# A change to a kernel

A Trainium2 kernel in raw Bass. Each change is traced through the code before it is run; then its result is given, and at the end why.

## The inputs

From the reference program:

~~~python
kernel_name = 'mk_seq_postln_d1_jaxref_r4_1cc643'
_drawn_inputs = setup_inputs
def setup_inputs(seed: int=0):
    np.random.seed(seed)
    _w = jnp.asarray
    def _L0_attn_setup():
        import jax, jax.numpy as jnp
        import numpy as np
        B, T, C = (4, 512, 256)
        H = 16
        D = C // H
        key = jax.random.key(seed)
        k1, k2, k3, k4, k5 = jax.random.split(key, 5)
        s = 0.02
        return {'x': jax.random.normal(k1, (B, T, C), dtype=jnp.float32), 'Wqkv': jax.random.normal(k2, (C, 3 * C), dtype=jnp.float32) * s, 'bqkv': jnp.zeros((3 * C,), dtype=jnp.float32), 'Wout': jax.random.normal(k3, (C, C), dtype=jnp.float32) * s, 'bout': jnp.zeros((C,), dtype=jnp.float32)}
    _L0_attn_in = _L0_attn_setup()
    def _L0_ffn_setup():
        import jax, jax.numpy as jnp
        import numpy as np
        D_IN, D_HID = (256, 1024)
        def _ternary(key, shape):
            return jax.random.randint(key, shape, -1, 2).astype(jnp.float32)
        def _tlin(x, w, s):
            return jnp.einsum('bsi,oi->bso', x, w) * s
        key = jax.random.key(seed)
        ks = jax.random.split(key, 12)
        inv = lambda fan: 1.0 / np.sqrt(fan).astype(np.float32)
        return {'x': jax.random.normal(ks[0], (4, 512, D_IN), dtype=jnp.float32), 'w1_w': _ternary(ks[1], (D_HID, D_IN)), 'w1_s': jax.random.uniform(ks[2], (D_HID,), dtype=jnp.float32) * inv(D_IN), 'w2_w': _ternary(ks[3], (D_HID, D_IN)), 'w2_s': jax.random.uniform(ks[4], (D_HID,), dtype=jnp.float32) * inv(D_IN), 'h1_w': _ternary(ks[5], (D_HID, D_HID)), 'h1_s': jax.random.uniform(ks[6], (D_HID,), dtype=jnp.float32) * inv(D_HID), 'h2_w': _ternary(ks[7], (D_HID, D_HID)), 'h2_s': jax.random.uniform(ks[8], (D_HID,), dtype=jnp.float32) * inv(D_HID), 'w3_w': _ternary(ks[9], (D_IN, D_HID)), 'w3_s': jax.random.uniform(ks[10], (D_IN,), dtype=jnp.float32) * inv(D_HID)}
    _L0_ffn_in = _L0_ffn_setup()
    _d = {'L0_attn_x': _L0_attn_in['x'], 'L0_attn_Wqkv': _L0_attn_in['Wqkv'], 'L0_attn_bqkv': _L0_attn_in['bqkv'], 'L0_attn_Wout': _L0_attn_in['Wout'], 'L0_attn_bout': _L0_attn_in['bout'], 'L0_ffn_w1_w': _L0_ffn_in['w1_w'], 'L0_ffn_w1_s': _L0_ffn_in['w1_s'], 'L0_ffn_w2_w': _L0_ffn_in['w2_w'], 'L0_ffn_w2_s': _L0_ffn_in['w2_s'], 'L0_ffn_h1_w': _L0_ffn_in['h1_w'], 'L0_ffn_h1_s': _L0_ffn_in['h1_s'], 'L0_ffn_h2_w': _L0_ffn_in['h2_w'], 'L0_ffn_h2_s': _L0_ffn_in['h2_s'], 'L0_ffn_w3_w': _L0_ffn_in['w3_w'], 'L0_ffn_w3_s': _L0_ffn_in['w3_s']}
    _x0 = _d['L0_attn_x']
    _d['L0_attn_x'] = jax.random.normal(jax.random.fold_in(jax.random.key(seed), 1), (16, 512, 256), dtype=_x0.dtype)
    del _x0
    return _d
def setup_inputs(seed=0):
    import zlib
    import numpy as np
    out = dict(_drawn_inputs(seed))
    spreads = {'L0_attn_bqkv': (0.0, 0.1), 'L0_attn_bout': (0.0, 0.1)}
    factors = {'L0_attn_Wqkv': 4.786,
     'L0_ffn_w1_w': 8.0,
     'L0_ffn_w1_s': 8.0,
     'L0_ffn_w2_w': 8.0,
     'L0_ffn_w2_s': 8.0,
     'L0_ffn_h1_w': 8.0,
     'L0_ffn_h1_s': 8.0,
     'L0_ffn_h2_w': 8.0,
     'L0_ffn_h2_s': 8.0,
     'L0_ffn_w3_w': 8.0,
     'L0_ffn_w3_s': 8.0}
    for name, (base, spread) in spreads.items():
        noise = np.random.default_rng([zlib.crc32(name.encode()), seed]).standard_normal(out[name].shape)
        drawn = base * np.exp(spread * noise) if base else spread * noise
        out[name] = jnp.asarray(drawn.astype(out[name].dtype))
    for name, factor in factors.items():
        out[name] = (out[name] * factor).astype(out[name].dtype)
    return out
~~~

## The kernel

This version passes the check below. Parts that the changes do not touch are left out, as marked.

~~~python
from contextlib import ExitStack
import numpy as np
import concourse.bass as bass
from concourse import mybir
F32 = mybir.dt.float32
F32R = mybir.dt.float32r
BF16 = mybir.dt.bfloat16
I32 = mybir.dt.int32
ACT = mybir.ActivationFunctionType
ALU = mybir.AluOpType
AX_X = mybir.AxisListType.X
P = 128
B, T, C = 16, 512, 256
H = 16
D = C // H
HID = 1024
SCALE = float(D) ** -0.5
EPS = 1e-5
NEG = -3.0e38
PIECE = 2048
LOW_BITS = 0xFFF
CB = C // P
KB = HID // P
TB = T // P
HALF = T // 2
G = 4
NG = H // G
PAIRS = G // 2
PARTS = 4
SROWS = PARTS * D
NM_ROWS = 2 * G
VW = D + 1
EXP_UNITS = [0, 4, 8, 10, 11]
MISC = 3
def plan_iteration():
    steps = []
# ... lines 37 to 132 stand in the diff
    return nc.alloc_sbuf_tensor_at(name, shape, dt, offset=base)
def build(nc, x, xT, w_qk, w_v, w_out, w_ffn, cols_in, b_out, s3, out):
    with ExitStack() as ctx:
        def sb(name, shape, dt=F32):
# ... lines 137 to 141 left out
        def dram(name, shape):
            return nc.dram_tensor(name, shape, F32, kind="Internal").ap()
# ... lines 144 to 147 left out
        W3 = sb("W3", [P, KB, C], F32R)
        FFN = (W1, W2, H1, H2, W3)
        Wqk = sb("Wqk", [P, CB, NG, P])
        Wv = sb("Wv", [P, CB, C])
        Wout = sb("Wout", [P, CB, C])
        Qs = sb("Qs", [P, 2, PAIRS, 2, T], F32R)
        Ks = sb("Ks", [P, 2, PAIRS, T], F32R)
# ... lines 155 to 157 left out
        th = over(nc, o_at, "th", [P, 2, HALF], F32)
# ... lines 159 to 161 left out
        Oc = sb("Oc", [P, CB, T])
        low_at = nc.sbuf_base
        Xhi = sb("Xhi", [P, KB, HALF], F32R)
        low = over(nc, low_at, "low_bits", [P, PIECE], I32)
        Xlo = sb("Xlo", [P, KB, HALF], F32R)
        Yhi = sb("Yhi", [P, KB, HALF], F32R)
        Ylo = sb("Ylo", [P, KB, HALF], F32R)
        x1Thi = sb("x1Thi", [P, CB, T], F32R)
        x1Tlo = sb("x1Tlo", [P, CB, T], F32R)
        full_h = sb("full_h", [P, HALF])
# ... lines 172 to 178 stand in the diff
        nm = sb("nm", [NM_ROWS, T], F32R)
        sel = over(nc, n_at, "sel", [4 * H, CB, P], F32R)
        mask = sb("mask", [P, T], BF16)
        ident = sb("ident", [P, P], F32R)
        b_tot = sb("b_tot", [P, C])
# ... lines 184 to 187 left out
        mx, mhl = sb("mx", [P, TB, G]), sb("mhl", [P, TB, 2 * G], F32R)
# ... lines 189 to 196 left out
        pS = psum("pS", [P, 2, T])
        pM = psum("pM", [P, 2, T])
        pO = psum("pO", [P, T])
        ring = psum("ring", [P, MISC, T])
# ... lines 201 to 207 left out
        qk_saved, nm_in, o_moved = map(sem, ("qk_saved", "nm_in", "o_moved"))
        stack_in = [sem("stack_in0"), sem("stack_in1")]
        den_in, rec_saved, rec_in, stored = map(sem, ("den_in", "rec_saved", "rec_in", "stored"))
        qk_ready, v_ready, e_ready, m_ready, pv_done = map(sem, ("qk_ready", "v_ready", "e_ready", "m_ready", "pv_done"))
        nt_ready, xt_ready, gu_ready, h_ready = map(sem, ("nt_ready", "xt_ready", "gu_ready", "h_ready"))
        f_ready, y_ready, r_ready = map(sem, ("f_ready", "y_ready", "r_ready"))
        qk_hi, exp_done, tanh_done, x_hi, h_full = map(sem, ("qk_hi", "exp_done", "tanh_done", "x_hi", "h_full"))
        o_out, nm_done, x1_hi, v_copied = map(sem, ("o_out", "nm_done", "x1_hi", "v_copied"))
        qk_lo, m_done, m_split, gated, ffn_full, h_lo = map(sem, ("qk_lo", "m_done", "m_split", "gated", "ffn_full", "h_lo"))
        x1_lo, rc_done, o_norm, ln1, ln2 = map(sem, ("x1_lo", "rc_done", "o_norm", "ln1", "ln2"))
        mask_done, x_lo, xr_ready, ln1_pow, ln2_pow = map(sem, ("mask_done", "x_lo", "xr_ready", "ln1_pow", "ln2_pow"))
# ... lines 219 to 223 left out
        SAVES = 16 * 5
        N_CONSTS = 10
        def need(eng, s, n):
            if not (isinstance(n, int) and n <= 0):
                eng.wait_ge(s, n)
        def held(eng):
            eng.sem_inc(passed, 1)
        def pipeline(eng, body):
            for i in (-1, 0, 1, 2):
                body(i, steps_of(i), i % 2)
            with nc.Fori(3, B - 2, 2, engines=bass.OrderedEngineSet([eng.engine]), hint_back_edge=True) as i:
                for n in range(2):
                    body(i + n, steps_of(None), (3 + n) % 2)
            for i in (B - 1, B, B + 1):
# ... lines 238 to 246 stand in the diff
        UNITS = NG * EXP_UNITS[-1]
        def u_of(kind, half, j):
            return (2 * half + (kind == "h2")) * KB + j
        def e_cols(kt):
            return T - kt * P
# ... lines 252 to 255 left out
        def _(sp):
# ... lines 257 to 263 left out
            sp.dma_start(Wout[:], w_out.rearrange("(c p) n -> p c n", p=P)).then_inc(params_in, 16)
# ... lines 265 to 349 left out
        def _(pool):
# ... lines 351 to 355 left out
            nc.gpsimd.memset(probs_a[2 * H:4 * H, 0, 0, 0:C], 0.0).then_inc(consts, 1)
# ... lines 357 to 361 left out
            nc.gpsimd.affine_select(out=eye, in_=eye, compare_op=ALU.not_equal, fill=1.0, base=0,
                                    pattern=[[-1, P]], channel_multiplier=1).then_inc(consts, 1)
            tri = mask[:, T - P:T]
            nc.gpsimd.affine_select(out=tri, in_=tri, compare_op=ALU.is_ge, fill=NEG, base=0,
                                    pattern=[[-1, P]], channel_multiplier=1).then_inc(consts, 1)
            for n in range(2):
                pool.wait_ge(consts, 8 + n)
                nc.gpsimd.affine_select(out=heads, in_=heads, compare_op=ALU.not_equal, fill=1.0, base=-n * H,
                                        pattern=[[-1, H], [0, D]], channel_multiplier=1).then_inc(consts, 1)
            def work(i, steps, odd):
# ... lines 372 to 389 stand in the diff
                            pool.wait_ge(setup_v, 4)
                        pool.wait_ge(x_in, (b + 1) * 16)
                        for t in range(TB):
                            row = xz[:, (odd + off) % 2, t]
                            add_b = nc.gpsimd.tensor_tensor(row, row, b_tot[:], ALU.add)
# ... lines 395 to 398 left out
                    elif kind == "ln2":
                        half, = a
                        pool.wait_ge(ln2, b * LN2 + 6 * half + 5)
# ... lines 402 to 404 left out
        def _(act):
            act.wait_ge(consts, 5)
            def work(i, steps, odd):
# ... lines 408 to 432 stand in the diff
                        need(act, nm_in, (b * NG + g) * 64)
                        nc.scalar.activation(nm[:], ring[0:NM_ROWS, BANKS[kind, off, a]], ACT.Copy).then_inc(nm_done, 1)
                    elif kind == "qk":
# ... lines 436 to 441 stand in the diff
                        kt, = a
                        act.wait_ge(v_ready, b * TB + kt + 1)
                        need(act, pv_done, b * (NG * TB))
                        if isinstance(b, int) and b == 0:
                            act.wait_ge(consts, N_CONSTS)
                        nc.scalar.activation(
                            Vo[:, kt, :, 0:D], ring[:, BANKS[kind, off, a], 0:C].rearrange("p (h d) -> p h d", d=D),
                            ACT.Copy).then_inc(v_copied, 1)
                    elif kind == "o_out":
                        g, = a
                        act.wait_ge(pv_done, b * (NG * TB) + (g + 1) * TB)
                        need(act, o_moved, (b * NG + g) * 80)
# ... lines 454 to 460 stand in the diff
                        act.wait_ge(xt_ready, b * CB + c + 1)
                        need(act, gu_ready, b * (2 * KB))
                        nc.scalar.activation(x1Thi[:, c], ring[:, BANKS[kind, off, a]], ACT.Copy).then_inc(x1_hi, 1)
                    elif kind == "gu":
# ... lines 465 to 471 stand in the diff
                        nc.scalar.activation(th[:, j % 2], ring[:, BANKS[kind, off, a], 0:HALF], ACT.Tanh,
                                             scale=s1_c[:, j:j + 1]).then_inc(tanh_done, 1)
                    elif kind == "ffn_hi":
# ... lines 475 to 481 stand in the diff
                        nc.scalar.activation(loaded, ones_c[0:1],
                                             ACT.Exp if name == "Exp" else ACT.Gelu).then_inc(tables, 1)
                    elif kind == "h_act":
                        kind, half, j = a
                        u = u_of(kind, half, j)
                        act.wait_ge(h_ready, b * 32 + u + 1)
                        need(act, h_lo, b * 32 + u)
                        src = ring[:, BANKS[kind, off, (half, j)], 0:HALF]
# ... lines 490 to 494 left out
                        nc.scalar.activation(full_h[:], src, ACT.Gelu, scale=sc).then_inc(h_full, 1)
            pipeline(act, work)
        @block.vector
        def _(dve):
            nc.vector.memset(Osb[0:G * D], 0.0).then_inc(osb_set, 1)
# ... lines 500 to 520 left out
            def weight_test():
                n, w, at = tests.pop(0)
                dve.wait_ge(weights_in[n], 16 * (w.shape[1] * w.shape[2] // PIECE))
                dve.wait_ge(setup_v, 5 + n_tests - len(tests) - 1)
# ... lines 525 to 527 left out
            def weight_bits():
# ... lines 529 to 533 left out
                nc.vector.tensor_copy(flag, pM[0:1, 0, 0:1]).then_inc(setup_v, 1)
            def work(i, steps, odd):
                if isinstance(i, int) and i == 1:
# ... lines 537 to 556 stand in the diff
                        top, rest = mhl[:, :, 0:G], mhl[:, :, G:2 * G]
                        nc.vector.tensor_scalar(top, mx[:], -1.0, None, ALU.mult).then_inc(m_split, 1)
                        dve.wait_ge(m_split, 2 * (b * NG + g) + 1)
                        nc.vector.scalar_tensor_tensor(out=rest, in0=mx[:], scalar=-1.0, in1=top.bitcast(F32),
                                                       op0=ALU.mult, op1=ALU.subtract).then_inc(m_split, 1)
                    elif kind == "qk":
                        g, = a
                        dve.wait_ge(qk_hi, b * NG + g + 1)
                        nc.vector.scalar_tensor_tensor(
                            out=c_lo[:], in0=ring[:, BANKS[kind, off, a]], scalar=bqk_c[:, g:g + 1],
                            in1=c_hi[:].bitcast(F32), op0=ALU.add, op1=ALU.subtract).then_inc(qk_lo, 1)
                    elif kind == "x1_turn":
                        c, = a
                        dve.wait_ge(x1_hi, b * CB + c + 1)
                        nc.vector.tensor_tensor(x1Tlo[:, c], ring[:, BANKS[kind, off, a]], x1Thi[:, c].bitcast(F32),
                                                ALU.subtract).then_inc(x1_lo, 1)
                    elif kind == "gu":
                        half, j = a
                        n = b * (2 * KB) + half * KB + j
                        gate, up = (ring[:, BANKS[kind, off, a], m * HALF:(m + 1) * HALF] for m in range(2))
                        dve.wait_ge(tanh_done, n + 1)
# ... lines 578 to 584 stand in the diff
                        layer, half, j = a
                        u = u_of(layer, half, j)
                        dve.wait_ge(h_full, b * 32 + u + 1)
                        hi, lo = (Yhi[:, j], Ylo[:, j]) if layer == "h1" else (Xhi[:, j], Xlo[:, j])
                        nc.vector.tensor_tensor(lo, full_h[:], hi.bitcast(F32), ALU.subtract).then_inc(h_lo, 1)
# ... lines 590 to 596 left out
                        nc.vector.tensor_tensor(rc[:, 1], dn[:], rc[:, 0].bitcast(F32), ALU.subtract).then_inc(rc_done, 1)
                    elif kind == "den_turn":
                        for m in range(CB):
# ... lines 600 to 612 stand in the diff
                            st = nc.vector.bn_stats(st1[:, t], xr[:, t])
                        st.then_inc(ln1, 1)
                    elif kind == "ln1_stats":
                        dve.wait_ge(ln1, b * LN1 + 4)
                        held(dve)
# ... lines 618 to 621 left out
                        nc.vector.tensor_scalar(rs1, mv1[:, :, 1], EPS, None, ALU.add).then_inc(ln1, 1)
                    elif kind == "ln1":
                        xr = xz[:, (odd + off) % 2]
                        dve.wait_ge(ln1_pow, b + 1)
                        for t in range(TB):
# ... lines 627 to 636 stand in the diff
                            scaled = nc.vector.tensor_tensor(f[:, t], f[:, t], s3b[:], ALU.mult)
                        scaled.then_inc(ln2, 1)
                        dve.wait_ge(ln2, at + 1)
                        nc.vector.tensor_tensor(two, f, two, ALU.add).then_inc(ln2, 1)
                    elif kind == "ln2_stats":
                        half, = a
                        at = b * LN2 + 6 * half
                        dve.wait_ge(ln2, at + 2)
                        for t in range(2):
                            st = nc.vector.bn_stats(st2[:, t], xz[:, (odd + off) % 2, 2 * half + t])
                        st.then_inc(ln2, 1)
                        dve.wait_ge(ln2, at + 3)
# ... lines 649 to 651 left out
                        mv.then_inc(ln2, 1)
                        dve.wait_ge(ln2, at + 4)
                        nc.vector.tensor_scalar(rs2, mv2[:, :, 1], EPS, None, ALU.add).then_inc(ln2, 1)
                    elif kind == "ln2":
# ... lines 656 to 661 left out
                        row.then_inc(ln2, 1)
            pipeline(dve, work)
        @block.tensor
        def _(pe):
            RELEASE = {
# ... lines 667 to 671 left out
                "ffn_out": lambda half: (ln2, LN2, 6 * half + 2),
                "y": lambda half: (ln1, LN1, 2 * half + 1),
                "x1_turn": lambda c: (x1_lo, CB, c + 1),
                "neg_max": lambda g: (nm_done, NG, g + 1),
# ... lines 676 to 683 stand in the diff
                        pe.wait_ge(s, (i + last_off) * per + nth)
                    taken[n] = (kind, off, a)
                    return ring[:, n]
                def parts(w, act):
                    return (w.bitcast(F32), act.bitcast(F32)) if general else (w, act)
# ... lines 689 to 722 stand in the diff
                        to = bank(kind, off, a)
                        for t in range(TB):
                            mm = nc.tensor.matmul(to[0:NM_ROWS, t * P:(t + 1) * P], mhl[:, t], ident[:],
                                                  start=True, stop=True)
                        mm.then_inc(nt_ready, 1)
                    elif kind == "pv":
                        g, kt = a
                        n = e_cols(kt)
                        if kt == 0:
                            if g == 0:
                                pe.wait_ge(v_copied, (b + 1) * TB)
                            need(pe, o_out, b * NG + g)
                        pe.wait_ge(mask_done, b * (NG * TB * PAIRS) + e_of(g, kt, PAIRS - 1) + 1)
# ... lines 736 to 741 left out
                        mm.then_inc(pv_done, 1)
                    elif kind == "qk":
# ... lines 744 to 748 left out
                        mm.then_inc(qk_ready, 1)
                    elif kind == "v":
                        kt, = a
                        to = bank(kind, off, a)
                        for c in range(CB):
                            mm = nc.tensor.matmul(to[:, 0:C], xTs[:, c, kt * P:(kt + 1) * P], Wv[:, c],
                                                  start=(c == 0), stop=(c == CB - 1))
                        mm.then_inc(v_ready, 1)
                    elif kind == "den_turn":
                        pe.wait_ge(rec_in, (b + 1) * 16)
                        for m in range(CB):
# ... lines 760 to 774 stand in the diff
                        to = bank(kind, off, a)
                        for t in range(TB):
                            mm = nc.tensor.transpose(to[:, t * P:(t + 1) * P], xz[:, (odd + off) % 2, t, c * P:(c + 1) * P], ident[:].bitcast(F32))
                        mm.then_inc(xt_ready, 1)
                    elif kind == "gu":
                        half, j = a
                        pe.wait_ge(x1_lo, (b + 1) * CB)
                        tok = slice(half * HALF, (half + 1) * HALF)
                        to = bank(kind, off, a)
                        for n, W in enumerate((W1, W2)):
                            for c in range(CB):
                                for X in (x1Thi, x1Tlo):
                                    w, x_part = parts(W[:, c, j * P:(j + 1) * P], X[:, c, tok])
                                    mm = nc.tensor.matmul(to[:, n * HALF:(n + 1) * HALF], w, x_part,
                                                          start=(c == 0 and X is x1Thi),
# ... lines 790 to 820 stand in the diff
                for i in (1, 2):
                    iteration(i, steps_of(i), i % 2, taken, general)
                with nc.Fori(3, B - 2, 2, engines=bass.OrderedEngineSet([pe.engine]), hint_back_edge=True) as i:
# ... lines 824 to 829 left out
            for c in range(CB):
                mm = nc.tensor.matmul(pM[:, 0, 0:C], th[:, c, 0:P], Wout[:, c], start=(c == 0), stop=(c == CB - 1))
            mm.then_inc(setup_t, 1)
# ... lines 833 to 872 left out
    args = {n: nc.dram_tensor(f"in_{n}", v.shape, F32, kind="ExternalInput").ap() for n, v in arrays.items()}
# ... lines 874 to 878 left out
~~~

## The check

Each version is built for the chip and then run in the instruction-level simulator with its race detector on. The run must end, and the outputs must be finite and agree with the reference within bounds. A version can fail by a data race, a semaphore race, a deadlock, NaN or inf, wrong values, a read of memory that it has not written, or a refusal by the build. The simulator fills memory that was never written with NaN and refuses most reads of bytes that still belong to an earlier tile.

## Change 1, to the kernel above

~~~diff
--- before.py
+++ after.py
@@ -37,96 +37,111 @@
     def add(kind, off, *args):
         steps.append((kind, off, args))
     def exps(g, between):
-        e = 0
-        for kt in range(TB):
-            for p in range(PAIRS):
-                add("exp", 0, g, kt, p)
-                steps.extend(between.get(e, []))
-                e += 1
-            if kt:
-                add("pv", 0, g, kt - 1)
+        for u in range(EXP_UNITS[-1]):
+            add("exp", 0, g, u)
+            steps.extend(between.get(u, []))
+            if u + 1 in EXP_UNITS[2:]:
+                add("pv", 0, g, EXP_UNITS.index(u + 1) - 2)
     def last_pv(g):
         add("pv", 0, g, TB - 1)
         add("o_out", 0, g)
         add("stack", 0 if g + 2 < NG else 1, (g + 2) % NG)
+    def unit(layer, off, half, j):
+        return [(layer, off, (half, j, 0)), (layer, off, (half, j, 1))]
     def hidden(layer, off, half, g, early, after):
         if not early:
             last_pv(g)
             steps.extend(after.get(-1, []))
         for j in range(early, KB):
-            add(layer, off, half, j)
+            steps.extend(unit(layer, off, half, j))
             waiting = [(layer, half, k) for k in range(early)] if j == early else []
-            for k, unit in enumerate(waiting):
-                steps.append(("h_act", off, unit))
+            for k, done in enumerate(waiting):
+                steps.append(("h_act", off, done))
                 if k == 0:
                     last_pv(g)
             if waiting:
                 steps.append(("h_rest", off, waiting.pop(0)))
             add("h_act", off, layer, half, j)
             steps.extend(after.get(j, []))
-            steps.extend(("h_rest", off, unit) for unit in waiting)
+            steps.extend(("h_rest", off, done) for done in waiting)
             add("h_rest", off, layer, half, j)
     def maxes(off, g):
-        return [("max", off, (g, t, p)) for t in reversed(range(TB)) for p in range(PAIRS)]
+        heads = [("max", off, (g, t, h)) for t in reversed(range(TB)) for h in range(G)]
+        return [heads[n:n + 2] for n in range(0, len(heads), 2)]
     def gated(off, half, at, others):
         between = {e: list(more) for e, more in others.items()}
         for e, n in at:
             between.setdefault(e, []).append(("gu", off, (half, n)))
             if n:
-                between.setdefault(e + (e == 6 and n == KB - 1), []).append(("ffn_hi", off, (half, n - 1)))
+                between.setdefault(e + (e == 8 and n == KB - 1), []).append(("ffn_hi", off, (half, n - 1)))
         return between
+    def neg(off, g):
+        return [("neg_split", off, (g,)), ("neg_max", off, (g,))]
     m = maxes(0, 1)
     add("table", 0, "Exp", 0)
-    exps(0, {0: [("y", -1, (0,)), m[0]], 1: [("y", -1, (1,))], 2: [("h2", -2, (1, 0))],
-             4: [m[1]], 5: [m[2]], 6: [("h2", -2, (1, 1))], 7: [("ln1_stats", -1, ()), m[3]]})
+    exps(0, {1: [("y", -1, (0, 0)), ("y", -1, (0, 1))] + m[0], 3: [("y", -1, (1, 0)), ("y", -1, (1, 1))],
+             5: unit("h2", -2, 1, 0), 8: m[1], 9: m[2], 10: unit("h2", -2, 1, 1) + [("ln1_stats", -1, ())] + m[3]})
     add("table", 0, "Gelu", 1)
-    hidden("h2", -2, 1, 0, 2, {2: [m[4]], 3: [m[5]], 4: [m[6]], 5: [m[7]], 6: [("neg_max", 0, (1,))]})
+    hidden("h2", -2, 1, 0, 2, {2: m[4], 3: m[5], 4: m[6], 5: m[7], 6: neg(0, 1)})
     add("table", 0, "Exp", 2)
-    add("ffn_out", -2, 1)
+    add("ffn_out", -2, 1, 0)
+    add("ffn_out", -2, 1, 1)
     m = maxes(0, 2)
     add("ln1", -1)
-    exps(1, gated(-1, 0, [(4, 0), (4, 1), (5, 2), (5, 3), (6, 4), (6, 5), (7, 6), (7, 7)],
-                  {0: [("qk", 0, (3,)), ("load_xT", 1, ()), m[0]], 1: [("x1_turn", -1, (0,))],
-                   2: [("x1_turn", -1, (1,))], 3: [m[1]], 5: [m[2]]}))
-    steps.append(m[3])
+    exps(1, gated(-1, 0, [(8, 0), (8, 1), (9, 2), (9, 3), (9, 4), (9, 5), (10, 6), (10, 7)],
+                  {1: [("qk", 0, (3,)), ("load_xT", 1, ())] + m[0], 3: [("x1_turn", -1, (0,))],
+                   5: [("x1_turn", -1, (1,))], 7: m[1], 9: m[2]}))
+    steps.extend(m[3])
     add("ffn_hi", -1, 0, KB - 1)
     add("table", 0, "Gelu", 3)
-    hidden("h1", -1, 0, 1, 0, {0: [m[4]], 1: [m[5]], 2: [m[6]], 3: [m[7]],
-                               4: [("neg_max", 0, (2,))], 5: [("ln2_stats", -2, (1,))], 6: [("ln2", -2, (1,))]})
+    hidden("h1", -1, 0, 1, 0, {0: m[4], 1: m[5], 2: m[6], 3: m[7],
+                               4: neg(0, 2), 5: [("ln2_stats", -2, (1,))], 6: [("ln2", -2, (1,))]})
     m = maxes(0, 3)
     add("table", 0, "Exp", 4)
     add("qk", 1, 0)
-    exps(2, {0: [("h2", -1, (0, 0))], 1: [m[0]], 2: [("h2", -1, (0, 1))], 3: [m[1]], 4: [m[2]], 6: [m[3]]})
+    exps(2, {1: unit("h2", -1, 0, 0), 3: m[0], 5: unit("h2", -1, 0, 1), 7: m[1], 8: m[2], 9: m[3]})
     add("table", 0, "Gelu", 5)
-    hidden("h2", -1, 0, 2, 2, {2: [m[4], ("load_x", 0, ())], 3: [m[5]], 4: [m[6]], 5: [m[7]], 6: [("neg_max", 0, (3,))]})
+    hidden("h2", -1, 0, 2, 2, {2: m[4] + [("load_x", 0, ())], 3: m[5], 4: m[6], 5: m[7], 6: neg(0, 3)})
     add("table", 0, "Exp", 6)
     add("qk", 1, 1)
-    add("ffn_out", -1, 0)
+    add("ffn_out", -1, 0, 0)
+    add("ffn_out", -1, 0, 1)
     m = maxes(1, 0)
     add("gu", -1, 1, 0)
-    exps(3, gated(-1, 1, [(0, 1), (1, 2), (2, 3), (3, 4), (4, 5), (5, 6), (6, 7)],
-                  {1: [m[0]]}))
-    steps.append(m[1])
+    exps(3, gated(-1, 1, [(1, 1), (3, 2), (5, 3), (7, 4), (8, 5), (9, 6), (9, 7)], {3: m[0]}))
+    steps.extend(m[1])
     add("ffn_hi", -1, 1, KB - 1)
     add("table", 0, "Gelu", 7)
-    hidden("h1", -1, 1, 3, 0, {-1: [("v", 1, (0,)), m[2]], 0: [m[3], ("v", 1, (1,)), ("den", 0, ())],
-                               1: [m[4], ("v", 1, (2,))], 2: [m[5], ("v", 1, (3,))], 3: [m[6], ("rec_save", 0, ())],
-                               4: [m[7], ("rec_load", 0, ())], 5: [("neg_max", 1, (0,)), ("qk", 1, (2,))],
+    hidden("h1", -1, 1, 3, 0, {-1: [("v", 1, (0,))] + m[2], 0: m[3] + [("v", 1, (1,)), ("den", 0, ())],
+                               1: m[4] + [("v", 1, (2,))], 2: m[5] + [("v", 1, (3,))], 3: m[6] + [("rec_save", 0, ())],
+                               4: m[7] + [("rec_load", 0, ())], 5: neg(1, 0) + [("qk", 1, (2,))],
                                6: [("ln2_stats", -1, (0,)), ("den_turn", 0, ())], 7: [("ln2", -1, (0,))]})
     return steps
 STEPS = plan_iteration()
-BANKED = [s for s in STEPS if s[0] in
-          ("qk", "v", "gu", "h1", "h2", "ffn_out", "y", "x1_turn", "neg_max")]
+PARTED = {"h1": 2, "h2": 2, "ffn_out": 1, "y": 1}
+def bank_of(kind, off, args):
+    return (kind, off, args[:PARTED[kind]]) if kind in PARTED else (kind, off, args)
 def ring_banks():
     at, banks = 0, {}
     for kind, off, args in STEPS:
-        n = 2 if kind == "den_turn" else 1 if (kind, off, args) in BANKED else 0
-        for m in range(n):
-            key = (kind, off, args + (m,)) if kind == "den_turn" else (kind, off, args)
-            banks[key] = at % MISC
-            at += 1
+        if kind == "den_turn":
+            keys = [(kind, off, (m,)) for m in range(CB)]
+        elif kind in ("qk", "v", "gu", "x1_turn", "neg_max") or kind in PARTED:
+            keys = [bank_of(kind, off, args)]
+        else:
+            keys = []
+        for key in keys:
+            if key not in banks:
+                banks[key] = at % MISC
+                at += 1
     return banks
 BANKS = ring_banks()
+def qk_before(half):
+    first = next(n for n, s in enumerate(STEPS) if s[0] == "gu" and s[2][0] == half)
+    return sum(s[0] == "qk" for s in STEPS[:first]) - sum(s[0] == "qk" and s[1] == 0 for s in STEPS)
+def gated_before(g):
+    at = next(n for n, s in enumerate(STEPS) if s[0] == "qk" and s[2] == (g,))
+    return sum(s[0] == "ffn_hi" for s in STEPS[:at])
 def steps_of(i):
     return [s for s in STEPS if i is None or 0 <= i + s[1] < B]
 def over(nc, base, name, shape, dt):
@@ -172,7 +187,9 @@
         xz = sb("xz", [P, 2, TB, C])
         probs_a = sb("probs_a", [P, PAIRS, 2, T])
         probs_b = sb("probs_b", [P, PAIRS, 2, T - P])
+        c_at = nc.sbuf_base
         c_hi = sb("c_hi", [P, T], F32R)
+        full_g = over(nc, c_at, "full_g", [P, 2, HALF], F32)
         c_lo = sb("c_lo", [P, T], F32R)
         xTs = sb("xTs", [P, CB, T])
         n_at = nc.sbuf_base
@@ -238,9 +255,17 @@
                 body(i, steps_of(i), i % 2)
         def e_of(g, kt, p):
             return (g * TB + kt) * PAIRS + p
-        def unit_of(g, kt, p, s):
-            wide = 2 * p + s if kt < 2 else p if kt == 2 else 0
-            return g * EXP_UNITS[-1] + EXP_UNITS[kt] + wide
+        def unit_of(g, kt, p):
+            last = EXP_UNITS[kt] + (2 * p + 1 if kt < 2 else p if kt == 2 else 0)
+            return g * EXP_UNITS[-1] + last
+        def heads_of(u):
+            kt = next(k for k in range(TB) if u < EXP_UNITS[k + 1])
+            n = u - EXP_UNITS[kt]
+            return kt, ([(n // 2, n % 2)] if kt < 2 else [(n, s) for s in range(2)] if kt == 2 else
+                        [(p, s) for p in range(PAIRS) for s in range(2)])
+        def pairs_done(u):
+            kt, heads = heads_of(u)
+            return kt, [p for p, s in heads if s == 1]
         def probs_of(kt, p):
             return (probs_b if kt % 2 else probs_a)[:, p]
         HEADS = NG * TB * G
@@ -372,18 +397,19 @@
                 for kind, off, a in steps:
                     b = i + off
                     if kind == "exp":
-                        g, kt, p = a
-                        if kt < 3 or p == PAIRS - 1:
-                            pool.wait_ge(exp_done, b * UNITS + unit_of(g, kt, p, 1) + 1)
+                        g, u = a
+                        kt, pairs = pairs_done(u)
+                        if pairs:
+                            pool.wait_ge(exp_done, b * UNITS + g * EXP_UNITS[-1] + u + 1)
                             held(pool)
-                            for m in (p,) if kt < 3 else range(PAIRS):
-                                tri_p = probs_of(kt, m)[:, :, 0:P]
-                                nc.gpsimd.affine_select(out=tri_p, in_=tri_p, compare_op=ALU.is_ge, fill=0.0, base=0,
-                                                        pattern=[[0, 2], [1, P]], channel_multiplier=-1).then_inc(mask_done, 1)
+                        for p in pairs:
+                            tri_p = probs_of(kt, p)[:, :, 0:P]
+                            nc.gpsimd.affine_select(out=tri_p, in_=tri_p, compare_op=ALU.is_ge, fill=0.0, base=0,
+                                                    pattern=[[0, 2], [1, P]], channel_multiplier=-1).then_inc(mask_done, 1)
                     elif kind == "ffn_hi":
                         half, j = a
                         pool.wait_ge(x_hi, b * (2 * KB) + half * KB + j + 1)
-                        nc.gpsimd.tensor_tensor(Xlo[:, j], th[:, j % 2], Xhi[:, j].bitcast(F32),
+                        nc.gpsimd.tensor_tensor(Xlo[:, j], full_g[:, j % 2], Xhi[:, j].bitcast(F32),
                                                 ALU.subtract).then_inc(x_lo, 1)
                     elif kind == "load_x":
                         if isinstance(b, int) and b == 0:
@@ -408,25 +434,20 @@
                 for kind, off, a in steps:
                     b = i + off
                     if kind == "exp":
-                        g, kt, p = a
-                        n = e_cols(kt)
+                        g, u = a
+                        kt, heads = heads_of(u)
+                        n, nth = e_cols(kt), g * EXP_UNITS[-1] + u
+                        p, s = heads[0]
                         need(act, pv_done, b * (NG * TB) + g * TB + kt - 1)
+                        act.wait_ge(e_ready, b * UNITS + nth + 1)
                         if kt < 2:
-                            for s in range(2):
-                                u = unit_of(g, kt, p, s)
-                                act.wait_ge(e_ready, b * UNITS + u + 1)
-                                nc.scalar.activation(probs_of(kt, p)[:, s, 0:n], pS[:, u % 2, 0:n], ACT.Exp,
-                                                     scale=SCALE).then_inc(exp_done, 1)
-                        elif kt == 2 or p == PAIRS - 1:
-                            u = unit_of(g, kt, p, 0)
-                            act.wait_ge(e_ready, b * UNITS + u + 1)
-                            if kt == 2:
-                                dst = probs_of(kt, p)[:, :, 0:n]
-                                src = pS[:, u % 2].rearrange("k (s n) -> k s n", s=2)
-                            else:
-                                dst = probs_b[:, :, :, 0:n].rearrange("k p s n -> k (p s) n")
-                                src = pS[:, u % 2].rearrange("k (e n) -> k e n", e=G)
-                            nc.scalar.activation(dst, src, ACT.Exp, scale=SCALE).then_inc(exp_done, 1)
+                            dst, src = probs_of(kt, p)[:, s, 0:n], pS[:, nth % 2, 0:n]
+                        elif kt == 2:
+                            dst, src = probs_of(kt, p)[:, :, 0:n], pS[:, nth % 2].rearrange("k (s n) -> k s n", s=2)
+                        else:
+                            dst = probs_b[:, :, :, 0:n].rearrange("k p s n -> k (p s) n")
+                            src = pS[:, nth % 2].rearrange("k (e n) -> k e n", e=G)
+                        nc.scalar.activation(dst, src, ACT.Exp, scale=SCALE).then_inc(exp_done, 1)
                     elif kind == "neg_max":
                         g, = a
                         act.wait_ge(nt_ready, b * NG + g + 1)
@@ -436,6 +457,7 @@
                         g, = a
                         act.wait_ge(qk_ready, b * NG + g + 1)
                         need(act, qk_saved, (b * NG + g) * SAVES)
+                        need(act, x_lo, (b - off - 1) * (2 * KB) + gated_before(g))
                         nc.scalar.activation(c_hi[:], ring[:, BANKS[kind, off, a]], ACT.Identity,
                                              bias=bqk_c[:, g:g + 1]).then_inc(qk_hi, 1)
                     elif kind == "v":
@@ -454,7 +476,7 @@
                         if g == 0:
                             need(act, r_ready, b * CB)
                         elif g % 2:
-                            need(act, x_lo, (b - 1) * (2 * KB) + (g + 1) // 2 * KB)
+                            need(act, ffn_full, (b - 1) * (2 * KB) + (g + 1) // 2 * KB)
                         nc.scalar.activation(Osb[:], pO[:], ACT.Copy).then_inc(o_out, 1)
                     elif kind == "x1_turn":
                         c, = a
@@ -465,7 +487,7 @@
                         half, j = a
                         n = half * KB + j
                         act.wait_ge(gu_ready, b * (2 * KB) + n + 1)
-                        need(act, x_lo, b * (2 * KB) + n - 1)
+                        need(act, ffn_full, b * (2 * KB) + n - 1)
                         if j == 0:
                             groups = (b + 1) * NG + 2 * half + 1
                             act.wait_ge(o_moved, (min(groups, B * NG) if isinstance(b, int) else groups) * 80)
@@ -475,7 +497,7 @@
                         half, j = a
                         act.wait_ge(ffn_full, b * (2 * KB) + half * KB + j + 1)
                         need(act, f_ready, b * 2 + half)
-                        nc.scalar.activation(Xhi[:, j], th[:, j % 2], ACT.Copy).then_inc(x_hi, 1)
+                        nc.scalar.activation(Xhi[:, j], full_g[:, j % 2], ACT.Copy).then_inc(x_hi, 1)
                     elif kind == "table":
                         name, n = a
                         need(act, tables, b * TABLES + n)
@@ -537,20 +559,19 @@
                     weight_bits()
                 for kind, off, a in steps:
                     b = i + off
-                    if tests and isinstance(i, int) and i == 0 and (kind == "neg_max" and a[0] != 1 or kind == "max" and off == 1):
+                    if tests and isinstance(i, int) and i == 0 and (kind == "neg_split" and a[0] != 1 or kind == "max" and off == 1 and a[2] % 2 == 0):
                         weight_test()
                     if kind == "max":
-                        g, t, p = a
+                        g, t, h = a
                         n = m_cols(t)
-                        nth = b * HEADS + (g * TB + TB - 1 - t) * G + 2 * p
+                        nth = b * HEADS + (g * TB + TB - 1 - t) * G + h
                         need(dve, m_split, 2 * (b * NG + g))
-                        for s in range(2):
-                            dve.wait_ge(m_ready, nth + s + 1)
-                            held(dve)
-                            nc.vector.tensor_tensor_reduce(
-                                pM[:, s, 0:n], pM[:, s, 0:n], mask[:, T - n:T], 1.0, NEG, ALU.add, ALU.max,
-                                mx[:, t, 2 * p + s:2 * p + s + 1]).then_inc(m_done, 1)
-                    elif kind == "neg_max":
+                        dve.wait_ge(m_ready, nth + 1)
+                        held(dve)
+                        nc.vector.tensor_tensor_reduce(
+                            pM[:, h % 2, 0:n], pM[:, h % 2, 0:n], mask[:, T - n:T], 1.0, NEG, ALU.add, ALU.max,
+                            mx[:, t, h:h + 1]).then_inc(m_done, 1)
+                    elif kind == "neg_split":
                         g, = a
                         dve.wait_ge(m_done, b * HEADS + (g + 1) * TB * G)
                         need(dve, nt_ready, b * NG + g)
@@ -578,7 +599,11 @@
                         nc.vector.scalar_tensor_tensor(out=th[:, j % 2], in0=th[:, j % 2], scalar=1.0, in1=up,
                                                        op0=ALU.add, op1=ALU.mult).then_inc(gated, 1)
                         dve.wait_ge(gated, n + 1)
-                        nc.vector.scalar_tensor_tensor(out=th[:, j % 2], in0=gate,
+                        if j == 0:
+                            saved = (b + 1) * NG + qk_before(half)
+                            dve.wait_ge(qk_saved, (min(saved, B * NG) if isinstance(b, int) else saved) * SAVES)
+                        need(dve, x_lo, n - 1)
+                        nc.vector.scalar_tensor_tensor(out=full_g[:, j % 2], in0=gate,
                                                        scalar=s2_c[:, j:j + 1], in1=th[:, j % 2],
                                                        op0=ALU.mult, op1=ALU.mult).then_inc(ffn_full, 1)
                     elif kind == "h_rest":
@@ -600,13 +625,13 @@
                             dve.wait_ge(r_ready, b * CB + m + 1)
                             nc.vector.tensor_tensor(Oc[:, m], Oc[:, m], ring[:, BANKS[kind, off, (m,)]],
                                                     ALU.mult).then_inc(o_norm, 1)
-                    elif kind == "y":
-                        half, = a
+                    elif kind == "y" and a[1]:
+                        half, _ = a
                         xr = xz[:, (odd + off) % 2]
                         two = xr[:, 2 * half:2 * half + 2]
                         dve.wait_ge(y_ready, b * 2 + half + 1)
                         dve.wait_ge(xr_ready, b + 1)
-                        nc.vector.tensor_tensor(two, ring[:, BANKS[kind, off, a]].rearrange("p (t c) -> p t c", c=C),
+                        nc.vector.tensor_tensor(two, ring[:, BANKS[bank_of(kind, off, a)]].rearrange("p (t c) -> p t c", c=C),
                                                 two, ALU.add).then_inc(ln1, 1)
                         dve.wait_ge(ln1, b * LN1 + 2 * half + 1)
                         for t in (2 * half, 2 * half + 1):
@@ -627,10 +652,10 @@
                             row = nc.vector.tensor_scalar(xr[:, t], xr[:, t], mv1[:, t, 0:1], rs1[:, t:t + 1],
                                                           ALU.subtract, ALU.mult)
                         row.then_inc(ln1, 1)
-                    elif kind == "ffn_out":
-                        half, = a
+                    elif kind == "ffn_out" and a[1]:
+                        half, _ = a
                         at = b * LN2 + 6 * half
-                        f = ring[:, BANKS[kind, off, a]].rearrange("p (t c) -> p t c", c=C)
+                        f = ring[:, BANKS[bank_of(kind, off, a)]].rearrange("p (t c) -> p t c", c=C)
                         two = xz[:, (odd + off) % 2, 2 * half:2 * half + 2]
                         dve.wait_ge(f_ready, b * 2 + half + 1)
                         for t in range(2):
@@ -676,8 +701,10 @@
                 "den_turn": lambda m: (o_norm, CB, m + 1),
             }
             def iteration(i, steps, odd, taken, general):
-                def bank(kind, off, a):
+                def bank(kind, off, a, first=True):
                     n = BANKS[kind, off, a]
+                    if not first:
+                        return ring[:, n]
                     if n in taken:
                         last, last_off, last_a = taken[n]
                         s, per, nth = RELEASE[last](*last_a)
@@ -689,34 +716,28 @@
                 for kind, off, a in steps:
                     b = i + off
                     if kind == "exp":
-                        g, kt, p = a
-                        n, slot = e_cols(kt), g % 2
-                        if kt == 0 and p == 0:
+                        g, u = a
+                        kt, heads = heads_of(u)
+                        n, slot, nth = e_cols(kt), g % 2, g * EXP_UNITS[-1] + u
+                        if u == 0:
                             pe.wait_ge(nm_in, (b * NG + g + 1) * 64)
-                        keys = [Ks[:, slot, m, kt * P:(kt + 1) * P] for m in range(PAIRS)]
-                        if kt < 2:
-                            for s in range(2):
-                                u = unit_of(g, kt, p, s)
-                                need(pe, exp_done, b * UNITS + u - 1)
-                                nc.tensor.matmul(pS[:, u % 2, 0:n], keys[p], Qs[:, slot, p, s, kt * P:T],
-                                                 start=True, stop=True).then_inc(e_ready, 1)
-                        elif kt == 2 or p == PAIRS - 1:
-                            u = unit_of(g, kt, p, 0)
-                            need(pe, exp_done, b * UNITS + u - 1)
-                            for k, m in enumerate((p,) if kt == 2 else range(PAIRS)):
-                                mm = nc.tensor.matmul(pS[:, u % 2, 2 * n * k:2 * n * (k + 1)], keys[m],
-                                                      Qs[:, slot, m, :, kt * P:T], start=True, stop=True)
-                            mm.then_inc(e_ready, 1)
+                        need(pe, exp_done, b * UNITS + nth - 1)
+                        for p in sorted({p for p, _ in heads}):
+                            wide = [k for k, (m, _) in enumerate(heads) if m == p]
+                            first, last = heads[wide[0]][1], heads[wide[-1]][1]
+                            mm = nc.tensor.matmul(pS[:, nth % 2, n * wide[0]:n * (wide[-1] + 1)],
+                                                  Ks[:, slot, p, kt * P:(kt + 1) * P],
+                                                  Qs[:, slot, p, first:last + 1, kt * P:T], start=True, stop=True)
+                        mm.then_inc(e_ready, 1)
                     elif kind == "max":
-                        g, t, p = a
+                        g, t, h = a
                         n, slot = m_cols(t), g % 2
-                        nth = b * HEADS + (g * TB + TB - 1 - t) * G + 2 * p
-                        if t == TB - 1 and p == 0:
+                        nth = b * HEADS + (g * TB + TB - 1 - t) * G + h
+                        if t == TB - 1 and h == 0:
                             pe.wait_ge(stack_in[slot], (b * 2 + g // 2 + 1) * 48)
-                        for s in range(2):
-                            need(pe, m_done, nth + s - 1)
-                            nc.tensor.matmul(pM[:, s, 0:n], Qs[:, slot, p, s, t * P:(t + 1) * P],
-                                             Ks[:, slot, p, 0:n], start=True, stop=True).then_inc(m_ready, 1)
+                        need(pe, m_done, nth - 1)
+                        nc.tensor.matmul(pM[:, h % 2, 0:n], Qs[:, slot, h // 2, h % 2, t * P:(t + 1) * P],
+                                         Ks[:, slot, h // 2, 0:n], start=True, stop=True).then_inc(m_ready, 1)
                     elif kind == "neg_max":
                         g, = a
                         pe.wait_ge(m_split, 2 * (b * NG + g + 1))
@@ -760,15 +781,16 @@
                             to = bank(kind, off, (m,))
                             nc.tensor.matmul(to, sel[2 * H:4 * H, m], rec[2 * H:4 * H], start=True, stop=True).then_inc(r_ready, 1)
                     elif kind == "y":
-                        half, = a
-                        pe.wait_ge(o_norm, (b + 1) * CB)
-                        to = bank(kind, off, a)
-                        for t in range(2):
-                            tok = slice((2 * half + t) * P, (2 * half + t + 1) * P)
-                            for c in range(CB):
-                                mm = nc.tensor.matmul(to[:, t * C:(t + 1) * C], Oc[:, c, tok], Wout[:, c],
-                                                      start=(c == 0), stop=(c == CB - 1))
-                        mm.then_inc(y_ready, 1)
+                        half, t = a
+                        if half == 0 and t == 0:
+                            pe.wait_ge(o_norm, (b + 1) * CB)
+                        to = bank(kind, off, (half,), t == 0)
+                        tok = slice((2 * half + t) * P, (2 * half + t + 1) * P)
+                        for c in range(CB):
+                            mm = nc.tensor.matmul(to[:, t * C:(t + 1) * C], Oc[:, c, tok], Wout[:, c],
+                                                  start=(c == 0), stop=(c == CB - 1))
+                        if t:
+                            mm.then_inc(y_ready, 1)
                     elif kind == "x1_turn":
                         c, = a
                         pe.wait_ge(ln1, (b + 1) * LN1)
@@ -790,31 +812,32 @@
                                                           stop=(c == CB - 1 and X is x1Tlo))
                         mm.then_inc(gu_ready, 1)
                     elif kind in ("h1", "h2"):
-                        half, j = a
+                        half, j, part = a
                         W, src = (H1, (Xhi, Xlo)) if kind == "h1" else (H2, (Yhi, Ylo))
                         s, n = (x_lo, b * (2 * KB) + (half + 1) * KB) if kind == "h1" else (h_lo, b * 32 + half * 16 + KB)
-                        to = bank(kind, off, a)[:, 0:HALF]
-                        for k in range(KB):
-                            if j == 0 and k in (0, KB - 1):
-                                pe.wait_ge(s, n - (k == 0))
+                        to = bank(kind, off, (half, j), part == 0)[:, 0:HALF]
+                        for k in range(part * KB // 2, (part + 1) * KB // 2):
+                            if j == 0 and k in (0, KB // 2, KB - 2, KB - 1):
+                                pe.wait_ge(s, n - (KB // 2 if k == 0 else KB - 1 - k))
                             for m, X in enumerate(src):
                                 w, x_part = parts(W[:, k, j * P:(j + 1) * P], X[:, k])
                                 mm = nc.tensor.matmul(to, w, x_part, start=(k == 0 and m == 0),
                                                       stop=(k == KB - 1 and m == 1))
-                        mm.then_inc(h_ready, 1)
+                        if part:
+                            mm.then_inc(h_ready, 1)
                     elif kind == "ffn_out":
-                        half, = a
-                        to = bank(kind, off, a)
-                        for t in range(2):
-                            tok = slice(t * P, (t + 1) * P)
-                            for k in range(KB):
-                                if t == 0 and k in (0, KB - 1):
-                                    pe.wait_ge(h_lo, b * 32 + half * 16 + 2 * KB - (k == 0))
-                                for m, X in enumerate((Xhi, Xlo)):
-                                    w, x_part = parts(W3[:, k], X[:, k, tok])
-                                    mm = nc.tensor.matmul(to[:, t * C:(t + 1) * C], x_part, w,
-                                                          start=(k == 0 and m == 0), stop=(k == KB - 1 and m == 1))
-                        mm.then_inc(f_ready, 1)
+                        half, t = a
+                        to = bank(kind, off, (half,), t == 0)
+                        tok = slice(t * P, (t + 1) * P)
+                        for k in range(KB):
+                            if t == 0 and k in (0, KB // 2, KB - 1):
+                                pe.wait_ge(h_lo, b * 32 + half * 16 + 2 * KB - (KB // 2 if k == 0 else KB - 1 - k))
+                            for m, X in enumerate((Xhi, Xlo)):
+                                w, x_part = parts(W3[:, k], X[:, k, tok])
+                                mm = nc.tensor.matmul(to[:, t * C:(t + 1) * C], x_part, w,
+                                                      start=(k == 0 and m == 0), stop=(k == KB - 1 and m == 1))
+                        if t:
+                            mm.then_inc(f_ready, 1)
                 for n, (kind, off, a) in taken.items():
                     taken[n] = (kind, off - 1, a)
             def ffn_iterations(taken, general):
~~~

### Trace

1. The hunks in order.
- Plan: `exps` runs over 11 units. `h1`, `h2`, `ffn_out` and `y` split in two parts, `max` goes per head, and `neg_split` precedes `neg_max`.
- `ring_banks`, `bank_of`: the parts share one ring bank. `qk_before` and `gated_before` are new counts.
- SBUF: `full_g` is laid over `c_hi`.
- Pool: masks follow units, and `Xlo` is computed from `full_g`.
- ACT: exp runs per unit, `qk` waits on `x_lo`, `o_out` and `gu` wait on `ffn_full`, and `ffn_hi` reads `full_g`.
- DVE: `max` per head, `neg_split`, and gu's last instruction writes `full_g` after waits on `qk_saved` and `x_lo`.
- PE: `bank(..., first)`, per-unit exp, split parts, and new `h_lo`/`x_lo` waits.

2. Does `exps` keep the pv order? `EXP_UNITS[2:]` is 8, 10, 11, so pv 0, 1, 2 follow units 7, 9, 10. ACT at kt=2 needs `g*TB + 1`, which is pv 0, issued by PE before unit 8. At kt=3 it needs pv 1, issued before unit 10. No cycle. With two slots, `exp_done >= nth - 1` covers the unit two back. In kt=3, `n*wide[0]:n*(wide[-1]+1)` gives 0:256 and 256:512, within one bank.

3. Do the split parts keep their banks? The two parts of a unit are adjacent in the plan. `if key not in banks` gives one slot, and `if not first: return ring[:, n]` skips the second claim. `taken` keeps `(half, j)` or `(half,)`, as the printed `RELEASE` lambda for `ffn_out` takes. `start` falls only at k=0, m=0, so accumulation continues across parts.

4. `max` per head: `nth - 1` on PE and `nth + 1` on DVE are the old values with `s` folded into h. `weight_test` fires on even h only, 8 times for off 1, as often as before.

5. Sizes: `c_hi` is 512*4 = 2048 bytes per partition and `full_g` is 2*256*4 = 2048. The overlay is exact, so the two names need mutual ordering.

6. Direction `full_g` to `c_hi`: ACT's `qk` waits `x_lo >= (b - off - 1)*16 + gated_before(g)`. With b - off = i, g=3 gives (i-1)*16 + 0, g=0 and g=1 give +8, and g=2 gives +16. These are exactly the `ffn_hi` steps earlier in the plan. Pool's subtraction also waits `x_hi`, so ACT's own read is finished. This direction holds.

7. Direction `c_hi` to `full_g`: DVE waits `saved = (b + 1) * NG + qk_before(half)` times `SAVES`. In the plan, `qk` (0,3) comes at unit 1 of `exps(1)`, ahead of gu half 0 at unit 8. One `qk` precedes it and one `qk` has off 0, so `qk_before(0)` = 1 - 1 = 0. For half 1, three precede, giving 2.

First trip: at i=1, gu has off -1, so b=0 and `saved` = 4. How many qk projections have been issued by then? Batch 0 gives four (three at i=-1, one at i=0). Batch 1 gives groups 0, 1, 2 at i=0 and group 3 at i=1, unit 1. That is eight. ACT's own wait, `(b * NG + g) * SAVES`, confirms the numbering: group (1,3) is complete at 8*80 = 640, while DVE waits for 4*80 = 320.

Middle trip, i=7: `saved` = 28 against 32 issued. At i=15, b=14: 60 against 64. At i=16, b=15: 64 against 64. The count is four groups short except at the end.

8. Does another chain order the saves of qk (i,3) before gu (i-1, half 0, j=0)? DVE's own `c_lo` reads `c_hi` on the same engine earlier, but the saves counted by `qk_saved` are DMAs. The Trainium skill's DMA page says the ordering a kernel author has is the completion semaphore at its full increment.
- PE's `stack_in` in `exps(1)` is for group 2. Group 3's stack is added by `last_pv(1)`, after all of gu half 0.
- ACT's gu wait is on `o_moved` for group 0, whose `o_out` precedes this qk.
- `x1_turn` uses `x1_hi` and `x1_lo`, and the qk's bank is released by engine work rather than by the save.
- ACT next waits past 640 only at qk (i+1,0), after gu half 0.

No printed line closes it. The sync queue's save code is left out, but the `qk_saved` numbering is fixed by ACT's wait. DVE can therefore write `full_g` while a save still reads `c_hi`.

9. DVE slot reuse: `need(dve, x_lo, n - 1)` covers item n-2 in slot `j % 2`. Half 1 places gu6, hi5, gu7, hi6 at unit 9. gu7 needs hi5, which precedes it on ACT. No deadlock. `th` is free once `ffn_full` has counted item n-2, so `n - 1` suffices.

10. h1 waits: at j=0 the set is k in (0, 4, 6, 7). k=0 waits n-4, k=4 waits n-3, k=6 waits n-1 and k=7 waits n. What covers k=5, which needs n-2? In half 0, h1's first bank is three after gu5, whose release is not printed, though a DVE reading of that bank is no proof of `x_lo` for item 5. The pv at kt=3 waits on Pool's mask for unit 10, which follows only hi4 on Pool (hi5 and hi6 follow unit 10). So PE has proof of five items, not six. `Xhi[:, 5]` and `Xlo[:, 5]` are read with nothing printed ordering them after ACT and Pool.

11. Are h2 and `ffn_out` alike exposed? In half 1, `ffn_out`'s bank follows h2 unit 6, neg and unit 7, so claiming it waits out unit 6: seven are done before k=0, and k=7 waits for the last. For h2 half 0, `qk` and h2 reuse the banks of h1 units 5 and 6. These close through bank reuse.

12. Forecast: no deadlock or build refusal is visible. Two missing orders are: the short `qk_saved` count on the shared `c_hi`/`full_g` bytes, present from i=1, b=0, and the missing k=5 wait in h1 half 0. The first is met earlier, at gu in the same iteration. Wrong values could follow, but the race detector should report the unordered write against the DMA read first.

Verdict before the run: it fails with a data race (chance of passing: 7 in 100).

### Result

The version failed with a data race.

~~~text
RaceCondition: Single-core race (core 0)
WRITE(full_g_54) without proper synchronization with prior op READ(c_hi) that updates qk_saved to 576, but this WRITE only waited on qk_saved >= 560. The prior op is SDMA packets on HWDGE queue of SP (qSPDynamicHW) engines 0,1,2,3,4,5,6,7,8,9,10,11,12,13,14,15 (#143 on engine 0).
Prior Instruction I-279 :  SP DMACopy wait:S[qk_lo]>=8 out=[dt.float32@qk_d_set+786432:[[2048, 128], [1, 512]]] in=[dt.float32@c_hi_set:[[512, 128], [1, 512]]] queue=qSPDynamicHW mode=Copy oob_is_err=True cce_op=AluOpType.bypass single_packet=False ant_dge_precooked=True  update:S[qk_saved]+=16
Current Instruction I-5686 : DVE TensorScalarPtr wait:S[qk_saved]>=320 out=[dt.float32@full_g_54_set:[[512, 128], [1, 256]]] in=[dt.float32@ring_set:[[1536, 128], [1, 256]], dt.float32@cols_set+16:[[40, 128], [1, 1]], dt.float32@th_49_set:[[512, 128], [1, 256]]] op0=AluOpType.mult reverse0=False op1=AluOpType.mult reverse1=False apply_transpose=False is_tensor_scalar_addr=False is_scalar_tensor_tensor=True is_tensor_tensor_scan=False negate_second_output=False  update:S[ffn_full]++1
~~~

## Trying a fix

Steps 7 and 8 found this: DVE's gate is 320, while SP's `c_hi` read raises `qk_saved` to 576 and belongs to group (1,3), complete at 640. The base must be `(b + 2) * NG`. Step 10's missing k=5 wait is mended too.

~~~diff
--- before.py
+++ after.py
@@ -601,5 +601,5 @@
                         dve.wait_ge(gated, n + 1)
                         if j == 0:
-                            saved = (b + 1) * NG + qk_before(half)
+                            saved = (b + 2) * NG + qk_before(half)
                             dve.wait_ge(qk_saved, (min(saved, B * NG) if isinstance(b, int) else saved) * SAVES)
                         need(dve, x_lo, n - 1)
@@ -818,5 +818,5 @@
                         to = bank(kind, off, (half, j), part == 0)[:, 0:HALF]
                         for k in range(part * KB // 2, (part + 1) * KB // 2):
-                            if j == 0 and k in (0, KB // 2, KB - 2, KB - 1):
+                            if j == 0 and k in (0, *range(KB // 2, KB)):
                                 pe.wait_ge(s, n - (KB // 2 if k == 0 else KB - 1 - k))
                             for m, X in enumerate(src):
~~~

With b = i - 1 the gate becomes (i + 1) * 4 groups for half 0 and two more for half 1, exactly the projections issued by then; `min` caps the tail at 64. DVE computes the needed `c_lo` earlier, so no cycle is visible, though the order of the left-out SP code could still hide one. The k=5 wait asks for n - 2, already owed by k=6. Another unordered reuse among the many moved steps remains the main risk. Chance of passing: 82 in 100.

The patched version failed with a data race.

~~~text
RaceCondition: Single-core race (core 0)
READ(Xlo) without proper synchronization with prior op WRITE(Xlo) which is DVE instruction #361, but this READ is only synchronized with DVE instructions through #360.
Prior Instruction I-5874 : DVE TensorTensor wait:S[h_full]>=15 out=[dt.float32r@Xlo_set+1536:[[2048, 128], [1, 256]]] in=[dt.float32@full_h_set:[[256, 128], [1, 256]], dt.float32@Xhi_set+1536:[[2048, 128], [1, 256]]] op=AluOpType.subtract  update:S[h_lo]++1
Current Instruction I-17515 :  PE Matmult out=[dt.float32@ring_set+512:[[1536, 128], [1, 256]]] in=[dt.float32r@W3_set+1536:[[2048, 128], [1, 256]], dt.float32r@Xlo_set+1536:[[2048, 128], [1, 128]]] start_tensor_calc=False stop_tensor_calc=False tile_size=(128, 128) tile_position=(0, 0) 
~~~

### A second try, on top of the first

The run shows the first faults gone and another, hidden behind them, exposed. `Xlo_set+1536` is `Xlo[:, 6]`; I-5874 waits for `h_full` 15, so it is h2 half 0, unit 6. The PE read with `W3` is `ffn_out`. Its waits at k=0 and k=4 prove four and five `h_lo` items; seven are needed at k=6, and only k=7 waits again. Step 11 relied on bank reuse, but ACT's Gelu is the ring bank's reader, so a claim likely proves only `h_full`. Seven of those imply six `h_lo`, since ACT waits for `h_lo` at u, hence PE is one DVE instruction short. A repair can give every k of the second half its own count, as `h1` and `h2` now have.

~~~diff
--- before.py
+++ after.py
@@ -831,5 +831,5 @@
                         tok = slice(t * P, (t + 1) * P)
                         for k in range(KB):
-                            if t == 0 and k in (0, KB // 2, KB - 1):
+                            if t == 0 and k in (0, *range(KB // 2, KB)):
                                 pe.wait_ge(h_lo, b * 32 + half * 16 + 2 * KB - (KB // 2 if k == 0 else KB - 1 - k))
                             for m, X in enumerate((Xhi, Xlo)):
~~~

The existing formula gives counts n - 2 at k=5 and n - 1 at k=6, each below the n already awaited at k=7, so no new deadlock can arise. The t=1 part follows in PE order. Both halves are covered, and the matching `h1`/`h2` loop is already complete. What remains is a chance of one more unordered access, behind left-out release or save code, that this race stopped the run from reaching. Chance of passing: 84 in 100.

The patched version passed the check.

The pass confirms the cure of both reported races. The `k=5` waits were not tested alone, nor was the patched version on a chip. In `ffn_out` the `k=6` wait is the one the message calls for. There, in half 0, `k=5` is already covered in the iterations that run group 3's `neg_max`: PE waits on `m_split` at `neg_max`, and in the plan `neg_split` comes after unit 5's `h_rest` on DVE. That also corrects the second try's "hence". Instruction #360 is the last of `neg_split`, directly before unit 6's `h_rest`, so it is that wait, not the six `h_lo`, that leaves PE one instruction short. In h2 `k=5` is likely covered by the bank claim, so the `k=5` wait there may be surplus. That the bank claim proves only `h_full` remains a guess at the left-out `RELEASE` entries. The overlay and split parts stay; no further printed place needs mending.

## Why change 1 failed

The Trainium skill's DMA page gives the rule for the overlay: only the full completion count shows that a DMA has finished. Before the change `c_hi` was not shared, since gu's last instruction wrote `th`. On a chip a late save could send gate values to DRAM as q or k.

The second fault has its own rule: a wait on `h_lo` by itself covers only the `h_lo` items that its count includes, and ACT's release of a ring bank does not stand for DVE's write to `Xlo` of the same unit. Before the change `ffn_out` waited at k=0 for all items but one, which covered every k up to 6, and for the last at k=7. The change lowered that first wait without giving each later k a count. The `h1` and `h2` loop was lowered in the same way.

The trace in hindsight. The forecast of a failure by data race was right, and steps 7 and 8 decided the first result. The messages settle step 8's doubt about the left-out save code: the save reads `c_hi` and counts in sixteens.

Step 11 was wrong about `ffn_out`. It took seven units as done from a bank claim, but a unit whose bank has been read need not have its `Xlo` part written, and the second run raced on that part at k=6, in half 0. The forecast in step 12 therefore missed this fault. Step 3's sentence that accumulation continues across parts is true of `h1` and `h2` only; each part of `ffn_out` and `y` is a whole accumulation group with its own `start`, which does no harm here.

Step 10's gap at k=5 in h1 half 0 agrees with the printed waits: k=4 waits for five items and k=5 needs six. No run reported it, and the wait was added before one could. Steps 10 and 11 lean on `RELEASE` entries that are left out; the patched version does not need them for the reads of `Xhi`, `Xlo`, `Yhi` and `Ylo`.

To carry over. When a buffer is laid over one that DMAs read, count the DMAs issued before the first overwrite, including those for batches that the pipeline runs ahead, and compare that total with the wait. When a wait is lowered, list what each later read needs, and accept a bank's release only as proof of the reader that it counts, of the earlier compute instructions of that reader's engine, and of what that reader itself was ordered after.
